# A change to a kernel

A Trainium2 kernel in raw Bass. Each change is traced through the code before it is run; then its result is given, and at the end why.

## The inputs

From the reference program:

~~~python
kernel_name = 'mk_perceiver_d1_seqx_r8_0be8db'
~~~

The reference program's inputs, by name, type and shape:

~~~text
x: float32 [1, 64, 512]
ctx_4096: float32 [1, 6272, 512]
L0_xattn_Wq: float32 [512, 4096]
L0_xattn_bq: float32 [4096]
L0_xattn_Wkv: float32 [512, 2048]
L0_xattn_bkv: float32 [2048]
L0_xattn_Wo: float32 [4096, 512]
L0_xattn_bo: float32 [512]
L0_attn_codes_attn: int32 [4, 512, 512]
L0_attn_scales_attn: float32 [4, 512, 8]
L0_attn_codes_gu: int32 [2, 1792, 512]
L0_attn_scales_gu: float32 [2, 1792, 8]
L0_attn_codes_down: int32 [512, 1792]
L0_attn_scales_down: float32 [512, 28]
L0_attn_lora_A_h: float32 [6, 16, 512]
L0_attn_lora_A_down: float32 [16, 1792]
L0_attn_lora_B_attn: float32 [4, 512, 16]
L0_attn_lora_B_gu: float32 [2, 1792, 16]
L0_attn_lora_B_down: float32 [512, 16]
L0_ffn_W_base: float32 [512, 512]
L0_ffn_b_base: float32 [512]
L0_ffn_enc0: float32 [32, 512]
L0_ffn_enc1: float32 [8, 512]
L0_ffn_coefs0: float32 [3, 512, 32]
L0_ffn_coefs1: float32 [3, 512, 8]
L0_ffn_mask0: bool [3, 512, 32]
L0_ffn_mask1: bool [3, 512, 8]
~~~

## The kernel

This version passes the check below. Parts that the changes do not touch are left out, as marked.

~~~python
from contextlib import ExitStack
import numpy as np
import concourse.bass as bass
from concourse import mybir
ALU = mybir.AluOpType
ACT = mybir.ActivationFunctionType
AX_X = mybir.AxisListType.X
F32 = mybir.dt.float32
F32R = mybir.dt.float32r
I32 = mybir.dt.int32
U16 = mybir.dt.uint16
U8 = mybir.dt.uint8
P = 128
HID = 512
KT = HID // P
TOK = 64
KEYS = 6272
D = 128
NKV = 8
G = 4
NH = NKV * G
ROWS = G * TOK
RT = ROWS // P
CT = 7
CHUNK = CT * P
NCH = KEYS // CHUNK
HALF = CHUNK // 2
SCALE = float(1.0 / np.sqrt(D))
FFN = 1792
FT = FFN // P
RANK = 16
R0, R1, NEXP = 32, 8, 3
RR = R0 + R1
QBLK = 64
# ... lines 35 to 38 left out
TW = 512
ATT_TILES = 4 * KT
GU_COLS = 2 * FFN // TW
GU_TILES = KT * GU_COLS
NT = ATT_TILES + GU_TILES + FT
EXTRA = NT - NCH * NKV
HW = TW // 2
PIECE = CHUNK // 4
PIECES = KT * (CHUNK // PIECE)
PAIR_PIECES = (5, 5, 5, 1)
EPS = 1e-5
LOWEST = -3.0e38
def split_matmuls(nc, out, hi, lo, rhi, rlo, start=True, stop=True):
    nc.tensor.matmul(out, hi, rhi, start=start, stop=False)
    nc.tensor.matmul(out, hi, rlo, start=False, stop=False)
    return nc.tensor.matmul(out, lo, rhi, start=False, stop=stop)
def wait_apart(eng, sem, value, passed):
    eng.wait_ge(sem, value)
    eng.sem_inc(passed, 1)
def perceiver_block(nc, x, ctx_t, wq, bq, wkv, bk, bv, wo, bo, codes, scales, lora_a, lora_a_down, lora_b,
                    lora_b_down, w_base, b_base, enc, coefs, mask, fourier, ident_in, out):
    with ExitStack() as top:
        def sem(name):
            return top.enter_context(nc.semaphore(name))
        def sb(stack, name, shape, dt):
            return stack.enter_context(nc.sbuf_tensor(name, shape, dt))
        def psum(stack, name, shape):
            return stack.enter_context(nc.psum_tensor(name, shape, F32))
        weights = nc.dram_tensor("expanded_weights", [NT - EXTRA, P, TW], F32).ap()
        four_dram = nc.dram_tensor("folded_fourier", [RR, HID], F32).ap()
# ... lines 69 to 88 left out
def prologue(nc, ctx_t, x, wq, bq, wkv, bk, bv, coefs, mask, fourier, ident_in, ident, acc, denom, maxes, bv_sb,
             bk_sb, four_dram, wkv_hi, wkv_lo, q_hi, q_lo, ctx_hi, ctx_lo, sem, sb, psum):
    STAGES = 3
    WQ_SLOTS = 3
    NG = NH // 8
    CTX_LOADS = KT // 2
    with ExitStack() as st:
# ... lines 96 to 122 left out
        def staged(n):
            slot = n % STAGES
            if n < KT:
                return wkv[:, n], stage[:, slot], wkv_hi[:, n], wkv_lo[:, n]
            k = 2 * (n - KT)
            place = stage[:, slot, 0:2 * CHUNK].rearrange("p (k c) -> p k c", k=2)
            return ctx_t[0, k:k + 2].rearrange("k p c -> p k c"), place, ctx_hi[:, k:k + 2], ctx_lo[:, k:k + 2]
        LOADS = KT + CTX_LOADS
        block = st.enter_context(nc.Block())
        @block.sync
        def _(sp):
            sp.dma_start(x_sb[:], x).then_inc(x_in, 16)
            sp.dma_start(ident[:], ident_in).then_inc(x_in, 16)
            for dst, src in ((bq_sb, bq), (bk_sb, bk), (bv_sb, bv)):
                sp.dma_start(dst[:], src).then_inc(vecs_in, 16)
            for g in range(NG * 2):
                if g >= WQ_SLOTS:
# ... lines 140 to 146 left out
        def _(act):
            def load(n):
                src, place, _, _ = staged(n)
                act.dma_start(place, src).then_inc(stage_in[n % STAGES], 16)
# ... lines 151 to 154 left out
            for n in range(LOADS):
                _, place, hi, _ = staged(n)
                act.wait_ge(stage_in[n % STAGES], 16 * (n // STAGES + 1))
                nc.scalar.activation(hi, place, ACT.Copy).then_inc(stage_rounded, 1)
                if n >= 1 and n - 1 + STAGES < LOADS:
                    act.wait_ge(stage_split, n)
                    load(n - 1 + STAGES)
        @block.gpsimd
        def _(pool):
            pool.dma_start(co[:], coefs).then_inc(coef_in, 16)
            pool.dma_start(mk[:], mask).then_inc(coef_in, 16)
            pool.dma_start(four[:], fourier).then_inc(coef_in, 16)
            nc.gpsimd.memset(acc[:], 0.0)
            nc.gpsimd.memset(denom[:], 0.0)
            nc.gpsimd.memset(maxes[:], LOWEST)
            pool.wait_ge(coef_in, 48)
            nc.gpsimd.tensor_copy(cm[:], mk[:]).then_inc(masked, 1)
            pool.wait_ge(masked, 1)
            nc.gpsimd.tensor_tensor(cm[:], cm[:], co[:], ALU.mult).then_inc(masked, 1)
            pool.wait_ge(masked, 2)
            nc.gpsimd.tensor_tensor(ws[:], cm[:, :, 0, :], cm[:, :, 1, :], ALU.add).then_inc(masked, 1)
            pool.wait_ge(masked, 3)
            nc.gpsimd.tensor_tensor(ws[:], ws[:], cm[:, :, 2, :], ALU.add).then_inc(summed, 1)
        @block.vector
        def _(dve):
# ... lines 180 to 183 left out
            dve.wait_ge(ln_step, 2)
            nc.vector.tensor_scalar(mv[:, 2:3], mv[:, 1:2], EPS, None, ALU.add).then_inc(var_ready, 1)
            dve.wait_ge(std_ready, 1)
            nc.vector.reciprocal(mv[:, 2:3], mv[:, 3:4]).then_inc(ln_step, 1)
# ... lines 188 to 193 left out
            def split_stage(n):
                _, place, hi, lo = staged(n)
                dve.wait_ge(stage_rounded, n + 1)
                nc.vector.tensor_tensor(lo, place, hi.bitcast(F32), ALU.subtract).then_inc(stage_split, 1)
            def finish_queries(g):
                dve.wait_ge(q_psum, 2 * g + 2)
                heads = q_f[:, g % 2].rearrange("p (h t) -> p h t", h=8)
                nc.vector.tensor_tensor(heads, p_q[:, g % 2].rearrange("p (h t) -> p h t", h=8),
                                        bq_sb[:, 8 * g:8 * g + 8].unsqueeze(2).broadcast_to([P, 8, TOK]),
                                        ALU.add).then_inc(q_biased, 1)
                dve.wait_ge(q_biased, g + 1)
                two = slice(2 * g, 2 * g + 2)
                q3 = q_f[:, g % 2].rearrange("p (h r) -> p h r", h=2)
                nc.vector.tensor_copy(q_hi[:, two], q3).then_inc(q_rounded, 1)
                dve.wait_ge(q_rounded, g + 1)
                nc.vector.tensor_tensor(q_lo[:, two], q3, q_hi[:, two].bitcast(F32), ALU.subtract)
            for n in range(LOADS):
                split_stage(n)
                if n == 2:
                    finish_queries(0)
                    dve.wait_ge(folded, 1)
                    nc.vector.tensor_scalar(w_four[:], p_w[:], 0.5, None, ALU.mult).then_inc(folded_out, 1)
                elif n > 2:
                    finish_queries(n - 2)
        @block.tensor
        def _(pe):
# ... lines 220 to 224 left out
            for g in range(2 * NG):
                pe.wait_ge(wq_in[g % WQ_SLOTS], 16 * (g // WQ_SLOTS + 1))
                if g >= 4 and g % 2 == 0:
                    pe.wait_ge(q_biased, g // 2 - 1)
                for h in range(4):
# ... lines 230 to 240 left out
def attention(nc, ctx_t, codes, scales, weights, ident, acc, denom, maxes, bk_sb,
              wkv_hi, wkv_lo, q_hi, q_lo, even_hi, even_lo, sem, sb, psum):
    with ExitStack() as st:
# ... lines 244 to 259 left out
        scale = sb(st, "scale", [P, TW], F32)
        code = sb(st, "code", [P, TW], I32)
        bit0 = sb(st, "bit0", [P, TW], U16)
        bit1 = sb(st, "bit1", [P, TW], U16)
        bit2 = sb(st, "bit2", [P, TW], U16)
        bit3 = sb(st, "bit3", [P, TW], U16)
        code16 = sb(st, "code16", [P, TW], U16)
        leaf = sb(st, "leaf", [P, 2, 5, HW], F32)
        p_kv = psum(st, "p_kv", [P, 2, 512])
        p_s = psum(st, "p_s", [P, 2, 512])
        p_t = psum(st, "p_t", [P, 2, 512])
        p_o = psum(st, "p_o", [P, 512])
        p_ot = psum(st, "p_ot", [P, 512])
        ctx_in, ctx_rounded, ctx_split = sem("ctx_in"), sem("ctx_rounded"), sem("ctx_split")
        kv_psum, kv_rounded, kv_split = sem("kv_psum"), sem("kv_rounded"), sem("kv_split")
        scores_psum, scores_out = sem("scores_psum"), sem("scores_out")
        stat_step, max_ready = sem("stat_step"), sem("max_ready")
        alpha_ready, exp_ready = sem("alpha_ready"), sem("exp_ready")
        pt_psum, pt_rounded, pt_split = sem("pt_psum"), sem("pt_rounded"), sem("pt_split")
        o_psum, o_out, ot_psum, ot_added = sem("o_psum"), sem("o_out"), sem("ot_psum"), sem("ot_added")
        code_in, scale_in = sem("code_in"), sem("scale_in")
        code_narrow, bits_ready = sem("code_narrow"), sem("bits_ready")
        leaves_ready, chosen, choice = sem("leaves_ready"), sem("chosen"), sem("choice")
        scaled = sem("scaled")
        weight_out = [sem(f"weight_out{b}") for b in range(2)]
        pool_passed, dve_passed = sem("pool_passed"), sem("dve_passed")
        NB = NCH * NKV
        KV_USES = CT + 4
        def v_use(s, h, t):
            return 2 + KV_USES * (4 * s + h // 2) + t
        def k_use(s, h, c):
            return 2 + KV_USES * (4 * s + h // 2) + CT + 2 * (h % 2) + c
        def v_bank(h, t):
            return (h // 2 + t) % 2
        def k_bank(h, c):
            return (h // 2 + 1 + c) % 2
        block = st.enter_context(nc.Block())
        @block.sync
        def _(sp):
            def load_ctx(s, piece, first=False):
                if not first:
                    sp.wait_ge(ctx_split, PIECES * (s - 1) + piece)
                k, q = piece // 4, piece % 4
                sp.dma_start(ctx_st[:], ctx_t[s, k, :, q * PIECE:(q + 1) * PIECE]).then_inc(ctx_in, 16)
            def codes_of(n, first=False):
                if not first:
                    sp.wait_ge(code_narrow, n)
                sp.dma_start(code[:], codes[n]).then_inc(code_in, 16)
            def scales_of(n, first=False):
                if not first:
                    sp.wait_ge(scaled, 2 * n)
                for b in range(2):
                    sp.dma_start(scale[b * QBLK:(b + 1) * QBLK, :],
                                 scales[n, b].partition_broadcast(QBLK)).then_inc(scale_in, 16)
            def tile_out(n):
                for b in range(2):
                    sp.wait_ge(scaled, 2 * n + b + 1)
                    sp.dma_start(weights[n, :, b * HW:(b + 1) * HW], leaf[:, b, 4, :]).then_inc(weight_out[b], 16)
            codes_of(0, True)
            scales_of(0, True)
            codes_of(1)
            def chunk(s, last):
                piece = 0
                for pair in range(NKV // 2):
                    n = NKV * s + 2 * pair
                    start = isinstance(n, int) and n == 0
                    def load(q):
                        if not last and q < PAIR_PIECES[pair]:
                            load_ctx(s + 1, piece + q, start and q == 0)
                    load(0)
                    if not start:
                        tile_out(n - 1)
                        scales_of(n)
                    load(1)
                    if not (last and pair == NKV // 2 - 1):
                        codes_of(n + 2)
                    load(2)
                    tile_out(n)
                    scales_of(n + 1)
                    load(3)
                    if not (last and pair == NKV // 2 - 1):
                        codes_of(n + 3)
                    load(4)
# ... lines 343 to 349 left out
                sp.wait_ge(weight_out[b], 16 * NB)
        @block.gpsimd
        def _(pool):
            def split_ctx(s, piece, half):
                n, k = PIECES * (s - 1) + piece, piece // 4
                keys = slice(piece % 4 * PIECE, (piece % 4 + 1) * PIECE)
                wait_apart(pool, ctx_rounded, n + 1, pool_passed)
                nc.gpsimd.tensor_tensor(ctx_lo[half][:, k, keys], ctx_st[:], ctx_hi[half][:, k, keys].bitcast(F32),
                                        ALU.subtract).then_inc(ctx_split, 1)
            def narrow(n, first=False):
                wait_apart(pool, code_in, 16 * (n + 1), pool_passed)
                if not first:
                    wait_apart(pool, bits_ready, n, pool_passed)
                nc.gpsimd.tensor_copy(code16[:], code[:]).then_inc(code_narrow, 1)
            def leaves(b, first_leaf, slots):
                for k, slot in enumerate(slots):
                    j = first_leaf + k
                    m = nc.gpsimd.tensor_scalar(leaf[:, b, slot, :], bit0[:, b * HW:(b + 1) * HW],
                                                NF4[2 * j + 1] - NF4[2 * j], NF4[2 * j], ALU.mult, ALU.add)
                m.then_inc(leaves_ready, 1)
            def low_leaves(n):
                wait_apart(pool, bits_ready, n + 1, pool_passed)
                if not (isinstance(n, int) and n == 0):
                    wait_apart(pool, scaled, 2 * n, pool_passed)
                for b in range(2):
                    leaves(b, 0, (0, 1, 2, 3))
            def high_leaves(n):
                for b in range(2):
                    wait_apart(pool, chosen, 4 * n + 1 + b, pool_passed)
                    if not (isinstance(n, int) and n == 0):
                        wait_apart(pool, weight_out[b], 16 * n, pool_passed)
                    leaves(b, 4, (1, 2, 3, 4))
            def apply_scales(n):
                wait_apart(pool, scale_in, 32 * (n + 1), pool_passed)
                for b in range(2):
                    wait_apart(pool, chosen, 4 * n + 3 + b, pool_passed)
                    nc.gpsimd.tensor_tensor(leaf[:, b, 4, :], leaf[:, b, 0, :], scale[:, b * HW:(b + 1) * HW],
                                            ALU.mult).then_inc(scaled, 1)
            narrow(0, True)
            def chunk(s, par, last):
                piece = 0
                for pair in range(NKV // 2):
                    n = NKV * s + 2 * pair
                    def split(q):
                        if not last and q < PAIR_PIECES[pair]:
                            split_ctx(s + 1, piece + q, 1 - par)
                    if not (isinstance(n, int) and n == 0):
                        apply_scales(n - 1)
                    low_leaves(n)
                    split(0)
                    high_leaves(n)
                    narrow(n + 1)
                    split(1)
                    apply_scales(n)
                    low_leaves(n + 1)
                    split(2)
                    if not (last and pair == NKV // 2 - 1):
                        narrow(n + 2)
                    split(3)
                    high_leaves(n + 1)
                    split(4)
                    piece += PAIR_PIECES[pair]
            chunk(0, 0, False)
            with pool.Fori(0, NCH // 2 - 1) as s2:
                chunk(2 * s2 + 1, 1, False)
                chunk(2 * s2 + 2, 0, False)
            chunk(NCH - 2, 1, False)
            chunk(NCH - 1, 0, True)
            apply_scales(NB - 1)
        @block.tensor
        def _(pe):
            def project_keys(use, bank, half, h, c, k):
                cols = slice(h * D, (h + 1) * D)
                keys = slice(c * HALF, (c + 1) * HALF)
                m = split_matmuls(nc, p_kv[:, bank, 0:HALF], wkv_hi[:, k, cols], wkv_lo[:, k, cols],
                                  ctx_hi[half][:, k, keys], ctx_lo[half][:, k, keys],
                                  start=(k == 0), stop=(k == KT - 1))
                if k == KT - 1:
                    m.then_inc(kv_psum, 1)
            def weighted_values(i, h):
                pe.wait_ge(pt_split, 4 * i + 4)
                pe.wait_ge(kv_split, v_use_of(i, h) + CT)
                if not static_first(i):
                    pe.wait_ge(o_out, i)
                d = slice((h % 2) * D, (h % 2 + 1) * D)
                for t in range(CT):
                    m = split_matmuls(nc, p_o[:, 0:ROWS], v_hi[:, t, d], v_lo[:, t, d], pt_hi[:, t], pt_lo[:, t],
                                      start=(t == 0), stop=(t == CT - 1))
                m.then_inc(o_psum, 1)
            def v_use_of(i, h):
                return 2 + ((i - (h % 2)) * KV_USES) // 2 if isinstance(i, int) else None
            def static_first(i):
                return isinstance(i, int) and i == 0
            def turn_output(i):
                pe.wait_ge(o_out, i + 1)
                if not static_first(i):
                    pe.wait_ge(ot_added, i)
                for r in range(RT):
                    m = nc.tensor.transpose(p_ot[:, r * D:(r + 1) * D], o_t[:, r * P:(r + 1) * P], ident[:])
                m.then_inc(ot_psum, 1)
            def turn_probs(i, c, skip):
                if c == 0:
                    pe.wait_ge(exp_ready, 2 * i + 2)
                if not skip:
                    pe.wait_ge(pt_split, 4 * i + c - 1)
                for t in range(2 * c, min(2 * c + 2, CT)):
                    for r in range(RT):
                        col = (t % 2) * ROWS + r * P
                        m = nc.tensor.transpose(p_t[:, c % 2, col:col + P], probs[:, r, t * P:(t + 1) * P], ident[:])
                m.then_inc(pt_psum, 1)
            def scores(i, h, kuse, static):
                for c in range(2):
                    pe.wait_ge(kv_split, kuse + c + 1)
                    for r in range(RT):
                        bank = p_s[:, r, 0:HALF] if c == 0 else p_kv[:, k_bank((h - 1) % NKV, r), 0:HALF]
                        if c == 0 and not static:
                            pe.wait_ge(scores_out, 4 * i - 3 + r)
                        m = split_matmuls(nc, bank, q_hi[:, h, r * P:(r + 1) * P],
                                          q_lo[:, h, r * P:(r + 1) * P], k_hi[:, c * HALF:(c + 1) * HALF],
                                          k_lo[:, c * HALF:(c + 1) * HALF])
                        m.then_inc(scores_psum, 1)
            def values(s, h, half):
                for t in range(CT):
                    if t < 2:
                        pe.wait_ge(scores_out, 4 * (NKV * s + h) + 4)
                    pe.wait_ge(kv_split, v_use(s, h, t) - 1)
                    cols = slice((NKV + h) * D, (NKV + h + 2) * D)
                    for k in range(KT):
                        keys = slice(t * P, (t + 1) * P)
                        m = split_matmuls(nc, p_kv[:, v_bank(h, t), 0:2 * D], ctx_hi[half][:, k, keys],
                                          ctx_lo[half][:, k, keys], wkv_hi[:, k, cols], wkv_lo[:, k, cols],
                                          start=(k == 0), stop=(k == KT - 1))
                    m.then_inc(kv_psum, 1)
            def prev_values(s, h):
                i = NKV * s + h - 1
                hp = (h - 1) % NKV
                pair = 4 * s + h // 2 - (1 if h % 2 == 0 else 0)
                pe.wait_ge(pt_split, 4 * i + 4)
                pe.wait_ge(kv_split, 2 + KV_USES * pair + CT)
                if not static_first(i):
                    pe.wait_ge(o_out, i)
                d = slice((hp % 2) * D, (hp % 2 + 1) * D)
# ... lines 492 to 495 left out
            def block_work(s, h, half, first, last):
                i = NKV * s + h
                first = first and h == 0
                last = last and h == NKV - 1
                kuse = 0 if first else k_use(s, h, 0) - 2 - (CT if h % 2 == 0 else 0)
                scores(i, h, kuse, first)
                if not first:
                    prev_values(s, h)
                if h % 2 == 0:
                    values(s, h, half)
                nh, nhalf = ((h + 1), half) if h + 1 < NKV else (0, 1 - half)
                if not last:
                    if nh == 0:
                        pe.wait_ge(ctx_split, PIECES * (s + 1))
                    pe.wait_ge(kv_split, k_use(s, h, 0) - 1)
                    pe.wait_ge(scores_out, 4 * i + 4)
                    for k in range(KT):
                        project_keys(None, k_bank(h, 0), nhalf, nh, 0, k)
                    if not first:
                        turn_output(i - 1)
                    turn_probs(i, 0, first)
                    pe.wait_ge(kv_split, k_use(s, h, 1) - 1)
                    project_keys(None, k_bank(h, 1), nhalf, nh, 1, 0)
                    turn_probs(i, 1, first)
                    project_keys(None, k_bank(h, 1), nhalf, nh, 1, 1)
                    project_keys(None, k_bank(h, 1), nhalf, nh, 1, 2)
                    turn_probs(i, 2, False)
                    project_keys(None, k_bank(h, 1), nhalf, nh, 1, 3)
                    turn_probs(i, 3, False)
                else:
                    turn_output(i - 1)
                    for c in range(4):
                        turn_probs(i, c, False)
            for c in range(2):
                for k in range(KT):
                    project_keys(None, k_bank(NKV - 1, c), 0, 0, c, k)
            for h in range(NKV):
                block_work(0, h, 0, True, False)
            with pe.Fori(0, NCH // 2 - 1) as s2:
                for h in range(NKV):
                    block_work(2 * s2 + 1, h, 1, False, False)
                for h in range(NKV):
                    block_work(2 * s2 + 2, h, 0, False, False)
            for h in range(NKV):
                block_work(NCH - 2, h, 1, False, False)
            for h in range(NKV):
                block_work(NCH - 1, h, 0, False, True)
            prev_values(NCH, 0)
            turn_output(NB - 1)
        @block.scalar
        def _(act):
            def round_kv(use, dst, src, bias=None):
                act.wait_ge(kv_psum, use + 1)
                nc.scalar.activation(dst, src, ACT.Identity, bias=0.0 if bias is None else bias).then_inc(kv_rounded, 1)
            def round_keys(use, bank, nh, c):
                round_kv(use, k_hi[:, c * HALF:(c + 1) * HALF], p_kv[:, bank, 0:HALF], bk_sb[:, nh:nh + 1])
            def round_probs(i, c):
                act.wait_ge(pt_psum, 4 * i + c + 1)
                n = min(2, CT - 2 * c)
                nc.scalar.activation(pt_hi[:, 2 * c:2 * c + n, :].rearrange("p t q -> p (t q)"),
                                     p_t[:, c % 2, 0:n * ROWS], ACT.Copy).then_inc(pt_rounded, 1)
            def output_out(i):
                act.wait_ge(o_psum, i + 1)
                nc.scalar.activation(o_t[:], p_o[:, 0:ROWS], ACT.Copy).then_inc(o_out, 1)
            def round_ctx(s, h, par, q, last):
                if last or q >= PAIR_PIECES[h // 2]:
                    return
                piece = sum(PAIR_PIECES[:h // 2]) + q
                act.wait_ge(ctx_in, 16 * (PIECES * s + piece + 1))
                keys = slice(piece % 4 * PIECE, (piece % 4 + 1) * PIECE)
                nc.scalar.activation(ctx_hi[1 - par][:, piece // 4, keys], ctx_st[:], ACT.Copy).then_inc(ctx_rounded, 1)
            def block_work(s, h, half, first, last):
                i = NKV * s + h
                par = h % 4
                act.wait_ge(max_ready, i + 1)
                nc.scalar.activation(alpha[:, par, :], drop[:], ACT.Exp).then_inc(alpha_ready, 1)
                for r in range(RT):
                    nc.scalar.activation(probs[:, r, :], probs[:, r, :], ACT.Exp, bias=negmax[:, r:r + 1],
                                         accum_out=rowsum[:, par, r:r + 1]).then_inc(exp_ready, 1)
                if not (first and h == 0):
                    output_out(i - 1)
                if h % 2 == 0:
                    for t in range(CT):
                        round_kv(v_use(s, h, t), v_hi[:, t], p_kv[:, v_bank(h, t), 0:2 * D])
                        if t == 0:
                            round_ctx(s, h, half, 0, last)
                else:
                    round_ctx(s, h, half, 3, last)
                if last and h == NKV - 1:
                    for c in range(4):
                        round_probs(i, c)
                    return
                nh = (h + 1) % NKV
                round_keys(k_use(s, h, 0), k_bank(h, 0), nh, 0)
                for c in range(3):
                    round_probs(i, c)
                    if c == 1 and h % 2 == 0:
                        round_ctx(s, h, half, 1, last)
                round_keys(k_use(s, h, 1), k_bank(h, 1), nh, 1)
                round_probs(i, 3)
                round_ctx(s, h, half, 2 if h % 2 == 0 else 4, last)
            for c in range(2):
                round_keys(c, k_bank(NKV - 1, c), 0, c)
            for h in range(NKV):
                block_work(0, h, 0, True, False)
            with act.Fori(0, NCH // 2 - 1) as s2:
                for h in range(NKV):
                    block_work(2 * s2 + 1, h, 1, False, False)
                for h in range(NKV):
                    block_work(2 * s2 + 2, h, 0, False, False)
            for h in range(NKV):
                block_work(NCH - 2, h, 1, False, False)
            for h in range(NKV):
                block_work(NCH - 1, h, 0, False, True)
            output_out(NB - 1)
        @block.vector
        def _(dve):
            def split_kv(use, dst, src, hi, bias=None):
                dve.wait_ge(kv_rounded, use + 1)
                if bias is None:
                    nc.vector.tensor_tensor(dst, src, hi.bitcast(F32), ALU.subtract).then_inc(kv_split, 1)
                else:
                    nc.vector.scalar_tensor_tensor(dst, src, bias, hi.bitcast(F32), ALU.add,
                                                   ALU.subtract).then_inc(kv_split, 1)
            def split_keys(use, bank, nh, c):
                keys = slice(c * HALF, (c + 1) * HALF)
                split_kv(use, k_lo[:, keys], p_kv[:, bank, 0:HALF], k_hi[:, keys], bk_sb[:, nh:nh + 1])
            def split_probs(i, c):
                dve.wait_ge(pt_rounded, 4 * i + c + 1)
                n = min(2, CT - 2 * c)
                nc.vector.tensor_tensor(pt_lo[:, 2 * c:2 * c + n, :].rearrange("p t q -> p (t q)"),
                                        p_t[:, c % 2, 0:n * ROWS],
                                        pt_hi[:, 2 * c:2 * c + n, :].rearrange("p t q -> p (t q)").bitcast(F32),
                                        ALU.subtract).then_inc(pt_split, 1)
            def add_output(i, h):
                dve.wait_ge(alpha_ready, i + 1)
                dve.wait_ge(ot_psum, i + 1)
                par = h % 4
                for r in range(RT):
                    nc.vector.scalar_tensor_tensor(denom[:, h, r:r + 1], denom[:, h, r:r + 1], alpha[:, par, r:r + 1],
                                                   rowsum[:, par, r:r + 1], ALU.mult, ALU.add)
                for r in range(RT):
                    m = nc.vector.scalar_tensor_tensor(acc[:, h, r, :], acc[:, h, r, :], alpha[:, par, r:r + 1],
                                                       p_ot[:, r * D:(r + 1) * D], ALU.mult, ALU.add)
                m.then_inc(ot_added, 1)
            def score_stats(i, h):
                for c in range(2):
                    for r in range(RT):
                        bank = p_s[:, r, 0:HALF] if c == 0 else p_kv[:, k_bank((h - 1) % NKV, r), 0:HALF]
                        dve.wait_ge(scores_psum, 4 * i + 2 * c + r + 1)
                        nc.vector.tensor_scalar(probs[:, r, c * HALF:(c + 1) * HALF], bank, SCALE, None,
                                                ALU.mult, ALU.max,
                                                accum_out=maxes[:, h, r, 1 + c:2 + c]).then_inc(scores_out, 1)
                dve.wait_ge(scores_out, 4 * i + 4)
                nc.vector.tensor_reduce(newmax[:], maxes[:, h], AX_X, ALU.max).then_inc(stat_step, 1)
                dve.wait_ge(stat_step, 2 * i + 1)
                nc.vector.tensor_scalar(negmax[:], newmax[:], -1.0, None, ALU.mult)
                nc.vector.tensor_tensor(drop[:], maxes[:, h, :, 0], newmax[:], ALU.subtract).then_inc(max_ready, 1)
                dve.wait_ge(max_ready, i + 1)
                nc.vector.tensor_copy(maxes[:, h, :, 0], newmax[:]).then_inc(stat_step, 1)
            def take_bits(n, first=False):
                dve.wait_ge(code_narrow, n + 1)
                if not (isinstance(n, int) and n == 0):
                    dve.wait_ge(chosen, 4 * n)
                for bit, dst in ((0, bit0), (1, bit1), (2, bit2), (3, bit3)):
                    m = nc.vector.tensor_scalar(dst[:], code16[:], 1 << bit, None, ALU.bitwise_and)
                m.then_inc(bits_ready, 1)
            def take(b, bit, slot, other):
                return nc.vector.copy_predicated(leaf[:, b, slot, :], bit[:, b * HW:(b + 1) * HW], leaf[:, b, other, :])
            def low_by_bit1(n, b):
                wait_apart(dve, leaves_ready, 4 * n + 1 + b, dve_passed)
                take(b, bit1, 0, 1)
                take(b, bit1, 2, 3).then_inc(choice, 1)
            def low_by_bit2(n, b):
                wait_apart(dve, choice, 6 * n + 1 + b, dve_passed)
                take(b, bit2, 0, 2).then_inc(chosen, 1)
            def high_by_bit1(n, b):
                wait_apart(dve, leaves_ready, 4 * n + 3 + b, dve_passed)
                take(b, bit1, 1, 2)
                take(b, bit1, 3, 4).then_inc(choice, 1)
            def high_by_bit2(n, b):
                wait_apart(dve, choice, 6 * n + 3 + b, dve_passed)
                take(b, bit2, 1, 3).then_inc(choice, 1)
            def all_by_bit3(n, b):
                wait_apart(dve, choice, 6 * n + 5 + b, dve_passed)
                take(b, bit3, 0, 1).then_inc(chosen, 1)
            def both_halves(n, *choices):
                for choose in choices:
                    for b in range(2):
                        choose(n, b)
            def block_work(s, h, first, last):
                i = NKV * s + h
                score_stats(i, h)
                if not (first and h < 2):
                    add_output(i - 2, (h - 2) % NKV)
                if h % 2 == 0:
                    if not (first and h == 0):
                        both_halves(i - 1, high_by_bit1, high_by_bit2)
                    for t in range(CT):
                        split_kv(v_use(s, h, t), v_lo[:, t], p_kv[:, v_bank(h, t), 0:2 * D], v_hi[:, t])
                        if t == 0 and not (first and h == 0):
                            both_halves(i - 1, all_by_bit3)
                        if t == 1:
                            take_bits(i)
                        if t in (3, 4):
                            low_by_bit1(i, t - 3)
                        if t == 5:
                            both_halves(i, low_by_bit2)
                        if t == 6:
                            both_halves(i, high_by_bit1, high_by_bit2, all_by_bit3)
                else:
                    both_halves(i, low_by_bit1, low_by_bit2)
                if last and h == NKV - 1:
                    add_output(i - 1, (h - 1) % NKV)
                    for c in range(4):
                        split_probs(i, c)
                    return
                nh = (h + 1) % NKV
                split_keys(k_use(s, h, 0), k_bank(h, 0), nh, 0)
                for c in range(3):
                    split_probs(i, c)
                    if c == 1 and h % 2 == 0:
                        take_bits(i + 1)
                split_keys(k_use(s, h, 1), k_bank(h, 1), nh, 1)
                split_probs(i, 3)
            for c in range(2):
                split_keys(c, k_bank(NKV - 1, c), 0, c)
            for h in range(NKV):
                block_work(0, h, True, False)
            with dve.Fori(1, NCH - 1) as s:
                for h in range(NKV):
                    block_work(s, h, False, False)
            for h in range(NKV):
                block_work(NCH - 1, h, False, True)
            both_halves(NB - 1, high_by_bit1, high_by_bit2, all_by_bit3)
            add_output(NB - 1, NKV - 1)
def tail(nc, codes, scales, wo, bo, weights, lora_a, lora_a_down, lora_b, lora_b_down, w_base, b_base, enc, out,
         ident, x, acc, denom, bv_sb, four_dram, sem, sb, psum):
    PAIRS = (NH + NT - EXTRA) // 2
    WB = 13
    XW = EXTRA * TW
    with ExitStack() as st:
        wring = sb(st, "wring", [P, WB, 2, TW], F32)
        rden = sb(st, "rden", [P, NKV, RT], F32)
        ot = sb(st, "ot", [P, NKV, ROWS], F32)
        x_sb = sb(st, "x_sb", [TOK, HID], F32)
        x_bo = sb(st, "x_bo", [TOK, HID], F32)
# ... lines 743 to 781 left out
        WO_BANK, TURN_BANK, RANK_BANK, QKV_BANK, DOWN_BANK = 2, 3, 4, 5, 7
        GU_BANKS = (5, 6)
# ... lines 784 to 790 left out
        SUMMED = range(NH // 2, NH // 2 + 3 * KT // 2)
        names = {}
        def step(name):
            if name not in names:
                names[name] = sem(name)
            return names[name]
        block = st.enter_context(nc.Block())
        @block.sync
        def _(sp):
            for n in range(PAIRS):
                if n >= WB:
                    old = n - WB
                    if old in SUMMED:
                        sp.wait_ge(step("qkv_summed"), max(1, old - SUMMED[0] - KT + 1))
                    else:
                        sp.wait_ge(w_used, old + 1 if old < SUMMED[0] else old + 1 - len(SUMMED))
                src = wo[2 * n:2 * n + 2] if 2 * n < NH else weights[2 * n - NH:2 * n - NH + 2]
                sp.dma_start(wring[:, n % WB], src.rearrange("t p c -> p t c")).then_inc(w_in[n % WB], 16)
            sp.wait_ge(step("final"), 1)
            sp.dma_start(out, res[:]).then_inc(step("stored"), 16)
            sp.wait_ge(step("stored"), 16)
        @block.gpsimd
        def _(pool):
            for e in range(EXTRA):
                tile = slice(e * TW, (e + 1) * TW)
                pool.dma_start(x_code[:, tile], codes[NT - EXTRA + e]).then_inc(x_in, 16)
                for b in range(2):
                    pool.dma_start(x_scale[b * QBLK:(b + 1) * QBLK, tile],
                                   scales[NT - EXTRA + e, b].partition_broadcast(QBLK)).then_inc(x_in, 16)
            for j in range(8):
                m = nc.gpsimd.memset(x_base[:, j:j + 1], NF4[2 * j])
            m.then_inc(step("leaf_bases"), 1)
            pool.wait_ge(x_in, 48 * EXTRA)
            nc.gpsimd.tensor_copy(x_code16[:], x_code[:]).then_inc(step("extra_narrow"), 1)
            pool.wait_ge(small_in, 16 * len(smalls))
            nc.gpsimd.tensor_tensor(x_bo[:], x_sb[:], bo_sb[:], ALU.add).then_inc(step("x_bo"), 1)
            pool.wait_ge(step("extra_chosen"), 1)
            nc.gpsimd.tensor_tensor(x_leaf[:, 1, :], x_leaf[:, 0, :], x_scale[:], ALU.mult).then_inc(
                step("extra_ready"), 1)
        @block.scalar
        def _(act):
            for dst, src in smalls:
                act.dma_start(dst, src).then_inc(small_in, 16)
            act.wait_ge(step("leaf_bases"), 1)
            act.wait_ge(step("extra_bits"), 1)
# ... lines 836 to 838 left out
            def root(n):
                act.wait_ge(step(f"variance{n}"), 1)
                nc.scalar.activation(mv[:, n, 3:4], mv[:, n, 2:3], ACT.Sqrt).then_inc(step(f"deviation{n}"), 1)
            root(0)
            for dst, src in late:
                act.dma_start(dst, src).then_inc(late_in, 16)
            for c in range(GU_COLS):
                act.wait_ge(step("gu_psum"), c + 1)
# ... lines 847 to 852 left out
        def _(dve):
            nc.vector.reciprocal(rden[:], denom[:]).then_inc(step("reciprocals"), 1)
            dve.wait_ge(step("reciprocals"), 1)
            def divide(h):
                for r in range(RT):
                    m = nc.vector.tensor_scalar(acc[:, h, r, :], acc[:, h, r, :], rden[:, h, r:r + 1], None, ALU.mult)
                m.then_inc(step("divided"), 1)
            def attention_t(h):
                dve.wait_ge(step("attn_turned"), h + 1)
                nc.vector.tensor_scalar(ot[:, h, :], pb[h % 2][:, 0:ROWS], bv_sb[:, h:h + 1], None,
                                        ALU.add).then_inc(step("attn_t"), 1)
            divide(0)
# ... lines 865 to 868 left out
            dve.wait_ge(step("extra_narrow"), 1)
            for bit in range(4):
                m = nc.vector.tensor_scalar(x_bits[:, bit, :], x_code16[:], 1 << bit, None, ALU.bitwise_and)
            m.then_inc(step("extra_bits"), 1)
            half = KT // 2
            for n in range(half):
                pairs = [NH // 2 + j * half + n for j in range(3)]
                for p in pairs[:2]:
                    dve.wait_ge(w_in[p % WB], 16 * (p // WB + 1))
                dst = qkv_sum[:, 2 * n:2 * n + 2]
                nc.vector.tensor_tensor(dst, wring[:, pairs[0] % WB], wring[:, pairs[1] % WB], ALU.add).then_inc(
                    step("q_k_summed"), 1)
            def take(bit, slot, other):
                return nc.vector.copy_predicated(x_leaf[:, slot, :], x_bits[:, bit, :], x_leaf[:, other, :])
            def extra_by_bit1():
                for j in range(0, 8, 2):
                    dve.wait_ge(step("extra_leaves"), j + 2)
                    m = take(1, j, j + 1)
                m.then_inc(step("by_bit1"), 1)
            def extra_by_bit2():
                dve.wait_ge(step("by_bit1"), 1)
                for j in range(0, 8, 4):
                    m = take(2, j, j + 2)
                m.then_inc(step("by_bit2"), 1)
            def extra_by_bit3():
                dve.wait_ge(step("by_bit2"), 1)
                take(3, 0, 4).then_inc(step("extra_chosen"), 1)
            dve.wait_ge(step("x_bo"), 1)
            dve.wait_ge(w_used, NH // 2)
            nc.vector.tensor_tensor(xa[:], pb[WO_BANK][0:TOK, :], x_bo[:], ALU.add).then_inc(step("rows0"), 1)
            def norm(n, rows, dst):
                dve.wait_ge(step(f"rows{n}"), 1)
                nc.vector.bn_stats(stats[:, n], rows).then_inc(step(f"moments{n}"), 1)
                dve.wait_ge(step(f"moments{n}"), 1)
                nc.vector.bn_aggr(mv[:, n, 0:2], stats[:, n]).then_inc(step(f"mean{n}"), 1)
                dve.wait_ge(step(f"mean{n}"), 1)
                nc.vector.tensor_scalar(mv[:, n, 2:3], mv[:, n, 1:2], EPS, None, ALU.add).then_inc(step(f"variance{n}"), 1)
                dve.wait_ge(step(f"deviation{n}"), 1)
                nc.vector.reciprocal(mv[:, n, 2:3], mv[:, n, 3:4]).then_inc(step(f"inverse{n}"), 1)
                dve.wait_ge(step(f"inverse{n}"), 1)
                nc.vector.tensor_scalar(dst, rows, mv[:, n, 0:1], mv[:, n, 2:3], ALU.subtract,
                                        ALU.mult).then_inc(step(f"normed{n}"), 1)
            def turned(name, dst, bank):
                dve.wait_ge(step(f"{name}_turned"), 1)
                nc.vector.tensor_copy(dst[:], bank[:, 0:KT * TOK].rearrange("p (k t) -> p k t", k=KT)).then_inc(
                    step(f"{name}_t"), 1)
            norm(0, xa[:], z[:])
            for n in range(half):
                p = NH // 2 + 2 * half + n
                dst = qkv_sum[:, 2 * n:2 * n + 2]
                dve.wait_ge(step("q_k_summed"), n + 1)
                dve.wait_ge(w_in[p % WB], 16 * (p // WB + 1))
                nc.vector.tensor_tensor(dst, dst, wring[:, p % WB], ALU.add).then_inc(step("qkv_summed"), 1)
            turned("z", zt, pb[TURN_BANK])
            dve.wait_ge(step("low_qkv"), 1)
            nc.vector.tensor_copy(e_qkv[:], pb[RANK_BANK][0:3 * RANK, 0:TOK]).then_inc(step("e_qkv"), 1)
            extra_by_bit1()
            dve.wait_ge(step("qkv_psum"), 1)
            nc.vector.tensor_scalar(av[:], pb[QKV_BANK][0:TOK, :], 1.0 / 3.0, None, ALU.mult).then_inc(step("av"), 1)
            turned("a", at, pb[TURN_BANK])
            dve.wait_ge(step("low_o"), 1)
# ... lines 930 to 939 left out
            def gated_t(c):
                dve.wait_ge(step("h_turned"), c + 1)
                nc.vector.tensor_copy(ht[:, 2 * c:2 * c + 2, :],
                                      pb[c % 2][:, 0:2 * TOK].rearrange("p (k t) -> p k t", k=2)).then_inc(
                    step("h_t"), 1)
            for c in range(GU_COLS):
                bank = pb[GU_BANKS[c % 2]]
                dve.wait_ge(step("exp_gate"), c + 1)
                nc.vector.tensor_scalar(gate[:, c % 2, 1], gate[:, c % 2, 0], 1.0, None, ALU.add).then_inc(
                    step("one_plus"), 1)
                dve.wait_ge(step("one_plus"), c + 1)
# ... lines 951 to 977 left out
        def _(pe):
            used = [0]
            def stream(dst, lhs, first, last=False):
                n = used[0]
                used[0] += 1
                pe.wait_ge(w_in[n % WB], 16 * (n // WB + 1))
                for j in range(2):
                    m = nc.tensor.matmul(dst, lhs[j], wring[:, n % WB, j], start=(first and j == 0),
                                         stop=(last and j == 1))
                m.then_inc(w_used, 1)
            def turn(name, src, dst):
                for k in range(KT):
                    m = nc.tensor.transpose(dst[:, k * TOK:(k + 1) * TOK], src[:, k * P:(k + 1) * P],
                                            ident[0:TOK, 0:TOK])
                m.then_inc(step(f"{name}_turned"), 1)
            def into_rank(dst, lhs, rhs, name):
                for k in range(len(lhs)):
                    m = nc.tensor.matmul(dst, lhs[k], rhs[k], start=(k == 0), stop=(k == len(lhs) - 1))
                m.then_inc(step(name), 1)
            wo_psum, qkv_psum = pb[WO_BANK][0:TOK, :], pb[QKV_BANK][0:TOK, :]
            down_psum = pb[DOWN_BANK][0:TOK, :]
            def turn_attention(h):
                pe.wait_ge(step("divided"), h + 1)
                if h >= 2:
                    pe.wait_ge(step("attn_t"), h - 1)
                for r in range(RT):
                    m = nc.tensor.transpose(pb[h % 2][:, r * P:(r + 1) * P], acc[:, h, r, :], ident[:])
                m.then_inc(step("attn_turned"), 1)
# ... lines 1006 to 1041 left out
            def turn_gated(c):
                pe.wait_ge(step("h_ready"), c + 1)
                if c >= 2:
                    pe.wait_ge(step("h_t"), c - 1)
                for j in range(2):
                    m = nc.tensor.transpose(pb[c % 2][:, j * TOK:(j + 1) * TOK], gate[:, c % 2, 4, j * P:(j + 1) * P],
                                            ident[0:TOK, 0:TOK])
                m.then_inc(step("h_turned"), 1)
# ... lines 1050 to 1086 left out
def fourier_matrix(n):
    t = np.arange(n)
    rows = np.zeros((n, n))
    rows[0] = 1.0 / np.sqrt(n)
    for f in range(1, (n - 1) // 2 + 1):
        rows[2 * f - 1] = np.sqrt(2.0 / n) * np.cos(2 * np.pi * f * t / n)
        rows[2 * f] = np.sqrt(2.0 / n) * np.sin(2 * np.pi * f * t / n)
    rows[n - 1] = (1.0 - 2.0 * (t % 2)) / np.sqrt(n)
    return rows.astype(np.float32)
def kernel(**inputs):
# ... lines 1097 to 1101 left out
    def k_tiles(m):
        return m.reshape(-1, P, m.shape[1]).transpose(1, 0, 2)
    def weight_tiles(m):
        o, i = m.shape
        return m.T.reshape(i // P, P, o // TW, TW).transpose(0, 2, 1, 3).reshape(-1, P, TW)
    def scale_tiles(m):
        o, b = m.shape
        return m.T.reshape(b // 2, 2, o // TW, TW).transpose(0, 2, 1, 3).reshape(-1, 2, TW)
    def all_tiles(f, att, gate_up, down):
        both = gate_up.reshape(2, GU_COLS, TW // 2, -1).transpose(1, 0, 2, 3).reshape(GU_COLS, TW, -1)
        return _np.concatenate([f(m) for m in att] + [f(m) for m in both] + [f(down)])
# ... lines 1113 to 1146 left out
    for name, m in laid.items():
        m = _np.ascontiguousarray(m)
        arrays[f"in_{name}"] = m
        args.append(nc.dram_tensor(f"in_{name}", m.shape, _mybir.dt.from_np(m.dtype), kind="ExternalInput").ap())
    args.append(nc.dram_tensor("out_x", (TOK, HID), _mybir.dt.float32, kind="ExternalOutput").ap())
# ... lines 1152 to 1155 left out
~~~

## The check

Each version is built for the chip and then run in the instruction-level simulator with its race detector on. The run must end, and the outputs must be finite and agree with the reference within bounds. A version can fail by a data race, a semaphore race, a deadlock, NaN or inf, wrong values, a read of memory that it has not written, or a refusal by the build. The simulator fills memory that was never written with NaN and refuses most reads of bytes that still belong to an earlier tile.

## Change 1, to the kernel above

~~~diff
--- before.py
+++ after.py
@@ -278,7 +278,7 @@
         pt_psum, pt_rounded, pt_split = sem("pt_psum"), sem("pt_rounded"), sem("pt_split")
         o_psum, o_out, ot_psum, ot_added = sem("o_psum"), sem("o_out"), sem("ot_psum"), sem("ot_added")
         code_in, scale_in = sem("code_in"), sem("scale_in")
-        code_narrow, bits_ready = sem("code_narrow"), sem("bits_ready")
+        code_narrow, bit0_ready, bits_ready = sem("code_narrow"), sem("bit0_ready"), sem("bits_ready")
         leaves_ready, chosen, choice = sem("leaves_ready"), sem("chosen"), sem("choice")
         scaled = sem("scaled")
         weight_out = [sem(f"weight_out{b}") for b in range(2)]
@@ -368,7 +368,7 @@
                                                 NF4[2 * j + 1] - NF4[2 * j], NF4[2 * j], ALU.mult, ALU.add)
                 m.then_inc(leaves_ready, 1)
             def low_leaves(n):
-                wait_apart(pool, bits_ready, n + 1, pool_passed)
+                wait_apart(pool, bit0_ready, n + 1, pool_passed)
                 if not (isinstance(n, int) and n == 0):
                     wait_apart(pool, scaled, 2 * n, pool_passed)
                 for b in range(2):
@@ -397,8 +397,8 @@
                         apply_scales(n - 1)
                     low_leaves(n)
                     split(0)
+                    narrow(n + 1)
                     high_leaves(n)
-                    narrow(n + 1)
                     split(1)
                     apply_scales(n)
                     low_leaves(n + 1)
@@ -517,10 +517,9 @@
                     pe.wait_ge(kv_split, k_use(s, h, 1) - 1)
                     project_keys(None, k_bank(h, 1), nhalf, nh, 1, 0)
                     turn_probs(i, 1, first)
-                    project_keys(None, k_bank(h, 1), nhalf, nh, 1, 1)
-                    project_keys(None, k_bank(h, 1), nhalf, nh, 1, 2)
+                    for k in range(1, KT):
+                        project_keys(None, k_bank(h, 1), nhalf, nh, 1, k)
                     turn_probs(i, 2, False)
-                    project_keys(None, k_bank(h, 1), nhalf, nh, 1, 3)
                     turn_probs(i, 3, False)
                 else:
                     turn_output(i - 1)
@@ -587,12 +586,13 @@
                     return
                 nh = (h + 1) % NKV
                 round_keys(k_use(s, h, 0), k_bank(h, 0), nh, 0)
-                for c in range(3):
+                for c in range(2):
                     round_probs(i, c)
-                    if c == 1 and h % 2 == 0:
-                        round_ctx(s, h, half, 1, last)
+                if h % 2 == 0:
+                    round_ctx(s, h, half, 1, last)
                 round_keys(k_use(s, h, 1), k_bank(h, 1), nh, 1)
-                round_probs(i, 3)
+                for c in range(2, 4):
+                    round_probs(i, c)
                 round_ctx(s, h, half, 2 if h % 2 == 0 else 4, last)
             for c in range(2):
                 round_keys(c, k_bank(NKV - 1, c), 0, c)
@@ -653,16 +653,22 @@
                 nc.vector.tensor_tensor(drop[:], maxes[:, h, :, 0], newmax[:], ALU.subtract).then_inc(max_ready, 1)
                 dve.wait_ge(max_ready, i + 1)
                 nc.vector.tensor_copy(maxes[:, h, :, 0], newmax[:]).then_inc(stat_step, 1)
-            def take_bits(n, first=False):
+            def take_bit0(n):
+                dve.wait_ge(code_narrow, n + 1)
+                if not (isinstance(n, int) and n == 0):
+                    dve.wait_ge(leaves_ready, 4 * n)
+                nc.vector.tensor_scalar(bit0[:], code16[:], 1, None, ALU.bitwise_and).then_inc(bit0_ready, 1)
+            def take_other_bits(n):
                 dve.wait_ge(code_narrow, n + 1)
                 if not (isinstance(n, int) and n == 0):
                     dve.wait_ge(chosen, 4 * n)
-                for bit, dst in ((0, bit0), (1, bit1), (2, bit2), (3, bit3)):
+                for bit, dst in ((1, bit1), (2, bit2), (3, bit3)):
                     m = nc.vector.tensor_scalar(dst[:], code16[:], 1 << bit, None, ALU.bitwise_and)
                 m.then_inc(bits_ready, 1)
             def take(b, bit, slot, other):
                 return nc.vector.copy_predicated(leaf[:, b, slot, :], bit[:, b * HW:(b + 1) * HW], leaf[:, b, other, :])
             def low_by_bit1(n, b):
+                wait_apart(dve, bits_ready, n + 1, dve_passed)
                 wait_apart(dve, leaves_ready, 4 * n + 1 + b, dve_passed)
                 take(b, bit1, 0, 1)
                 take(b, bit1, 2, 3).then_inc(choice, 1)
@@ -696,28 +702,39 @@
                         if t == 0 and not (first and h == 0):
                             both_halves(i - 1, all_by_bit3)
                         if t == 1:
-                            take_bits(i)
+                            take_bit0(i)
+                            take_other_bits(i)
                         if t in (3, 4):
                             low_by_bit1(i, t - 3)
                         if t == 5:
                             both_halves(i, low_by_bit2)
-                        if t == 6:
-                            both_halves(i, high_by_bit1, high_by_bit2, all_by_bit3)
+                    high_by_bit1(i, 0)
                 else:
-                    both_halves(i, low_by_bit1, low_by_bit2)
+                    take_other_bits(i)
+                    both_halves(i, low_by_bit1)
                 if last and h == NKV - 1:
+                    both_halves(i, low_by_bit2)
                     add_output(i - 1, (h - 1) % NKV)
                     for c in range(4):
                         split_probs(i, c)
                     return
                 nh = (h + 1) % NKV
                 split_keys(k_use(s, h, 0), k_bank(h, 0), nh, 0)
-                for c in range(3):
-                    split_probs(i, c)
-                    if c == 1 and h % 2 == 0:
-                        take_bits(i + 1)
+                if h % 2 == 0:
+                    split_probs(i, 0)
+                    high_by_bit1(i, 1)
+                    split_probs(i, 1)
+                    both_halves(i, high_by_bit2)
+                    take_bit0(i + 1)
+                else:
+                    both_halves(i, low_by_bit2)
+                    split_probs(i, 0)
+                    split_probs(i, 1)
                 split_keys(k_use(s, h, 1), k_bank(h, 1), nh, 1)
+                split_probs(i, 2)
                 split_probs(i, 3)
+                if h % 2 == 0:
+                    both_halves(i, all_by_bit3)
             for c in range(2):
                 split_keys(c, k_bank(NKV - 1, c), 0, c)
             for h in range(NKV):
~~~

### Trace

1. The diff, in order.
   - Semaphore `bit0_ready` is added.
   - `low_leaves` waits on it instead of `bits_ready`.
   - Pool `narrow(n + 1)` moves ahead of `high_leaves(n)` (`code16`, `code`).
   - PE projects k = 1, 2, 3 into `k_bank(h, 1)` before `turn_probs(i, 2)`.
   - ACT runs `round_keys(..., 1)` before `round_probs(i, 2)`.
   - DVE splits `take_bits` into `take_bit0` and `take_other_bits`, and `low_by_bit1` gains a wait on `bits_ready`.
   - In DVE `block_work` the choices and splits move. The choices touch `bit1` to `bit3`, `leaf`, `choice` and `chosen`.

2. Writes of `bit0`. Its only readers are the Pool `leaves`, which add 4 to `leaves_ready` per tile: two low, two high. `take_bit0(n)` waits for `4 * n`. At n=1 that is 4, which is `high_leaves(0)` with b=1 finished. At n=2 it is 8. The last is n=55 (NB=56), value 220. The old content is fully read before each write. Tile 0 skips the wait and has no earlier reader.

3. Reads of `bit0`. `low_leaves(n)` waits for `bit0_ready` n+1. `take_bit0(0)` and `take_bit0(2)` run at t == 1 of even blocks, and `take_bit0(1)` runs near the end of block 0. Each tile gets exactly one call: even i at t == 1, odd i through `take_bit0(i + 1)`. In the last chunk h=6 supplies tile 55, and h=7 supplies only its other bits. No count is skipped or doubled.

4. Does `low_leaves` now run too early over `leaf`? The old `bits_ready` wait implied `chosen >= 4 * n`. The new `bit0_ready` does not: tile 1's bit 0 is taken before `all_by_bit3(0)`. The remaining wait is `scaled, 2 * n`. For n=1 it needs both `apply_scales(0)` writes, which wait for `chosen` 3 and 4, the two `all_by_bit3(0)` results. Slots 0 to 3 are thus free; slot 4, read by `tile_out`, is not written by the low leaves. `scaled` closes this.

5. `bit1` to `bit3`. `take_other_bits(n)` waits for `chosen` 4n, after the last `bit3` read of tile n-1. In an odd block that read sits at the end of the preceding even block; in an even block it is at t == 0, before t == 1. The reader `low_by_bit1` can no longer infer ready bits from Pool's leaves, since those follow only bit 0. The line `wait_apart(dve, bits_ready, n + 1, dve_passed)` supplies the same-engine read-after-write fence that the Trainium skill's VectorE page says is needed. Readers of `bit2` and `bit3` come later behind it.

6. `code16`. `narrow(n + 1)` waits for `bits_ready` n+1, carried by the last of the three readers. `take_bit0(n)` is issued earlier than that in every case, and the skill's TensorE page calls the VectorE queue strict FIFO. For tile 1, `take_bit0(1)` waits for `code_narrow` 2 and `take_other_bits(1)` waits for the same; `narrow(2)` waits for `bits_ready` 2. No overwrite reaches an unread value. `code` is refilled only after `code_narrow` reaches the tile number.

7. Counts of `choice`. Even tile: `low_by_bit1` gives 6n+1 and 6n+2, `high_by_bit1(i, 0)` and `(i, 1)` give 6n+3 and 6n+4, `high_by_bit2` gives 6n+5 and 6n+6. Odd tile: two low in its block, high in the following even block or, for tile 55, after the loops. `chosen` is low twice, then final twice. All waits name the intended increments, and each semaphore has one incrementing engine.

8. Could block 0 deadlock? DVE stops at `high_by_bit1(0, 0)` for `leaves_ready` 3. Pool needs `low_leaves(0)`, then `split(0)` (ACT rounds piece 0 after t == 0), then `narrow(1)` (`code_in` 32, `bits_ready` 1 from t == 1), then `chosen` 1 from t == 5. All of these precede the DVE stop. `take_bit0(1)` then needs `code_narrow` 2 and `leaves_ready` 4, both ahead of Pool's `split(1)`. `apply_scales(0)` needs the end of DVE block 0, which needs only PE and ACT key and probability work. ACT's `round_ctx` q=1 needs the load behind `split(0)` and `scaled` 2n, and q=2 needs `split(1)` and `narrow(1)`. None of these needs a later DVE item.

9. Odd block. ACT stops at `round_ctx` q=3, whose load follows `scales_of(n + 1)` and `split(2)`. Pool reaches `split(2)` after `apply_scales(n)` and `low_leaves(n + 1)`, both fed by the finished even block. `narrow(n + 2)` then needs `take_other_bits` at the start of the odd DVE path. `high_leaves(n + 1)` needs `low_by_bit2` after `split_keys` c=0, which ACT feeds after q=3. The q=4 load needs `split(3)` and `narrow(n + 2)`, both before `high_leaves(n + 1)`. The ring has no cycle. In a middle chunk, say s=3, the same relative values hold, plus `weight_out` 16n, whose `tile_out(n - 1)` SP issues before it can block on anything later.

10. Keys and probabilities. PE order: c0, turns 0 and 1 around k=0 of c1, k=1..3, turns 2 and 3. ACT: keys c0, probs 0, 1, keys c1, probs 2, 3. DVE: the same order. `turn_probs(i, 2)` waits for `pt_split` 4i+1 and turn 3 for 4i+2; both come before `split_keys` c1 in DVE order. Is `p_t[:, 0]` read while rewritten? `split_probs(i, 0)` ends first, and `round_probs(i, 0)` before it. The c1 bank is still entered behind `kv_split, k_use(s, h, 1) - 1`. Transposes go to other banks, so the accumulating group keeps its written bits. In block h=7 of the last chunk the `else` branch of PE, ACT's early return and DVE's early return are unchanged in kind, with four turns each.

11. `k_hi` and `probs`. `round_keys` c1 waits for `kv_psum`, which PE raises after its `scores(i)` reads. `score_stats(i + 1)` writes `probs` after `scores_psum` of the next block, issued by PE after turn 3. `ctx_hi` rounding of q=1 keeps its place after probs 1.

12. Legality and left-out code. The new operations are the old `bitwise_and` forms on the same SBUF operands; one semaphore is added and no memory. Parts of `chunk` and `prev_values` are left out; their printed waits suffice here.

13. Forecast: no open fault was found. The riskiest access is the Pool write of `leaf` slots 0 to 3 behind only `bit0_ready`, and `wait_apart(pool, scaled, 2 * n, pool_passed)` closes it. A clean pass is expected.

Verdict before the run: it passes the check (chance of passing: 90 in 100).

### Result

The version passed the check.

## Why change 1 passed

A near version failed with a data race:

~~~text
RaceCondition: Single-core race (core 0)
READ(bit1) without proper synchronization with prior op WRITE(bit1) which is DVE instruction #39, but this READ is only synchronized with DVE instructions through #38.
Prior Instruction I-10887 : DVE TensorScalarPtr wait:S[code_narrow]>=1 out=[dt.uint16@bit1_set:[[512, 128], [1, 512]]] in=[dt.uint16@code16_set:[[512, 128], [1, 512]], 2] op0=AluOpType.bitwise_and reverse0=False op1=AluOpType.bypass reverse1=False apply_transpose=False is_tensor_scalar_addr=False is_scalar_tensor_tensor=False is_tensor_tensor_scan=False negate_second_output=False 
[cut]
~~~

From that version to this one:

~~~diff
--- before.py
+++ after.py
@@ -669,4 +669,5 @@
                 return nc.vector.copy_predicated(leaf[:, b, slot, :], bit[:, b * HW:(b + 1) * HW], leaf[:, b, other, :])
             def low_by_bit1(n, b):
+                wait_apart(dve, bits_ready, n + 1, dve_passed)
                 wait_apart(dve, leaves_ready, 4 * n + 1 + b, dve_passed)
                 take(b, bit1, 0, 1)
~~~

The change lets `low_leaves` start on `bit0_ready`, which `take_bit0` raises before `take_other_bits` writes `bit1`. In the passing kernel `low_leaves` waited for `bits_ready`, raised by the last of the four extractions. The DVE wait on `leaves_ready` in `low_by_bit1` therefore also covered `bit1`. After the change `leaves_ready` covers only the `bit0` write, and `low_by_bit1` would read `bit1` unfenced. The line that keeps it right is `wait_apart(dve, bits_ready, n + 1, dve_passed)`.

The near version differs by that line alone. Its message names READ(bit1) against WRITE(bit1), DVE instruction #39, an AND with 2 under `code_narrow>=1`: the `bit1` write of `take_other_bits(0)`. The read is covered only through #38, likely the `bit0` write of `take_bit0(0)`. The message does not print the reader; the first `take(b, bit1, 0, 1)` is likely.

The deciding rule comes from the message and from the skill's VectorE page: program order on DVE does not by itself make a same-engine read-after-write safe. Pool's early write into `leaf` is closed separately by `scaled` at `2 * n`, which follows both `all_by_bit3` results of the tile before.

On a chip. No chip run of this version is shown, and a pass in the simulator leaves that open.

The trace in hindsight. The forecast was right. Step 5 decided it: it found that Pool's leaves "follow only bit 0" and quoted the added `bits_ready` wait, which is the near version's only difference. Step 13 calls the `leaf` write "behind only `bit0_ready`" the riskiest access; its closing line is real, but the near run shows the failure at `bit1`. The pass settles for the checker the deadlock doubts of steps 8 and 9 and the reordered probabilities of step 10. Step 12 names the partly left-out `chunk` and `prev_values`; no deciding line is missing.

To carry over. When a cross-engine wait is narrowed to an earlier result of a group, list what the old wait also covered through the return semaphore. Check that each same-engine reader of the later results comes behind a wait on their completion or an explicit drain.
